# A change to a kernel

A Trainium2 kernel in raw Bass. Each change is traced through the code before it is run; then its result is given, and at the end why.

## The inputs

From the reference program:

~~~python
kernel_name = 'mk_adaln_attn_ffn_d4_seqx_r8_b33b12'
~~~

The reference program's inputs, by name, type and shape:

~~~text
x: float32 [4, 256, 256]
fside_BxSxS_0: float32 [4, 256, 256]
cond_512: float32 [4, 64]
L0_cond_w: float32 [256]
L0_cond_u: float32 [256]
L0_attn_qkv_w: float32 [768, 256]
L0_attn_qkv_norm_w: float32 [256]
L0_attn_proj_w: float32 [256, 256]
L0_attn_proj_norm_w: float32 [256]
L0_attn_norm_w: float32 [256]
L0_attn_s: float32 [16]
L0_cond2_w: float32 [256]
L0_cond2_u: float32 [256]
L0_ffn_router_w: float32 [8, 256]
L0_ffn_w_gate_up: float32 [8, 256, 1024]
L0_ffn_w_down: float32 [8, 512, 256]
L0_ffn_shared_gate_up: float32 [256, 1024]
L0_ffn_shared_down: float32 [512, 256]
L1_cond_w: float32 [256]
L1_cond_u: float32 [256]
L1_attn_global_tokens: float32 [1, 16, 256]
L1_attn_ln_scale: float32 [256]
L1_attn_ln_bias: float32 [256]
L1_attn_Wq: float32 [256, 256]
L1_attn_Wk: float32 [256, 256]
L1_attn_Wv: float32 [256, 256]
L1_attn_Wo: float32 [256, 256]
L1_cond2_w: float32 [256]
L1_cond2_u: float32 [256]
L1_ffn_Wg: float32 [8, 256]
L1_ffn_W1: float32 [896, 256]
L1_ffn_W2: float32 [256, 896]
L1_ffn_W3: float32 [896, 256]
L1_ffn_A1: float32 [8, 32, 256]
L1_ffn_B1: float32 [8, 896, 32]
L1_ffn_A2: float32 [8, 32, 896]
L1_ffn_B2: float32 [8, 256, 32]
L1_ffn_A3: float32 [8, 32, 256]
L1_ffn_B3: float32 [8, 896, 32]
L2_cond_w: float32 [256]
L2_cond_u: float32 [256]
L2_attn_w_qkv: float32 [5120, 256]
L2_attn_w_o: float32 [256, 2048]
L2_attn_q_norm_w: float32 [128]
L2_attn_q_norm_b: float32 [128]
L2_attn_k_norm_w: float32 [128]
L2_attn_k_norm_b: float32 [128]
L2_cond2_w: float32 [256]
L2_cond2_u: float32 [256]
L2_ffn_w_gate_up: float32 [1408, 256]
L2_ffn_w_down: float32 [256, 704]
L3_cond_w: float32 [256]
L3_cond_u: float32 [256]
L3_attn_norm_w: float32 [256]
L3_attn_W_skip: float32 [512, 256]
L3_attn_W_in: float32 [512, 256]
L3_attn_conv_w: float32 [512, 1, 4]
L3_attn_conv_b: float32 [512]
L3_attn_Wd1: float32 [128, 512]
L3_attn_Wd2: float32 [512, 128]
L3_attn_bd2: float32 [512]
L3_attn_WB: float32 [16, 512]
L3_attn_WC: float32 [16, 512]
L3_attn_A_log: float32 [512, 16]
L3_attn_W_D: float32 [512]
L3_attn_W_out: float32 [256, 512]
L3_cond2_w: float32 [256]
L3_cond2_u: float32 [256]
L3_ffn_rg_w: float32 [16, 256]
L3_ffn_ru_w: float32 [16, 256]
L3_ffn_extra_scale: float32 [16]
L3_ffn_extra_bias: float32 [16]
L3_ffn_Wg: float32 [16, 176, 256]
L3_ffn_Wu: float32 [16, 176, 256]
L3_ffn_Wd: float32 [16, 256, 176]
L3_ffn_Sg: float32 [352, 256]
L3_ffn_Su: float32 [352, 256]
L3_ffn_Sd: float32 [256, 352]
~~~

## The kernel

This version passes the check below. Parts that the changes do not touch are left out, as marked.

~~~python
import concourse.bass as bass
from concourse import mybir
F32 = mybir.dt.float32
BF16 = mybir.dt.bfloat16
ALU = mybir.AluOpType
ACT = mybir.ActivationFunctionType
AX = mybir.AxisListType.X
P = 128
C = 256
CT = C // P
NB, T = 4, 256
TOK = NB * T
TT = TOK // P
HALF = 512
NH = TOK // HALF
# ... lines 16 to 22 stand in the diff
        self.base, self.per = 0, 0
class Token:
    def __init__(self, counter, n, loop, back=0):
        self.counter, self.n, self.loop, self.back = counter, n, loop, back
class Loop:
    def __init__(self, count):
        self.count, self.var, self.dry, self.done = count, None, True, False
        self.base, self.per = {}, {}
class Machine:
# ... lines 32 to 36 left out
    def counter(self, name):
        c = Counter(self.nc, name)
        self.counters.append(c)
# ... lines 40 to 42 left out
    def release(self, name, *tokens):
        self.free[name] = tokens
    def freed(self, name):
        return self.free.get(name, ())
    def fence(self, sp=True):
        for lane in self.lanes + ([self.sp] if sp else []):
            for other in self.lanes:
                lane.wait(Token(other.counter, other.counter.n, None))
        self.free = {}
    def run_loop(self, count, body):
# ... lines 53 to 62 left out
        last = {k: tuple(Token(t.counter, t.n, loop, 1) for t in v) for k, v in self.free.items()}
# ... lines 64 to 83 left out
class Lane:
# ... lines 85 to 122 left out
    def do(self, build, *waits):
        return self.issue(build, *waits)
    def quiet(self, build, *waits):
# ... lines 126 to 128 left out
def build_program(nc, d, out):
    m = Machine(nc)
    PE, A, V, G, SP = m.pe, m.act, m.dve, m.pool, m.sp
    def sb(name, shape, dt=F32):
        return nc.alloc_sbuf_tensor(name, shape, dt)
    banks = [nc.alloc_psum_tensor(f"bank{i}", [P, 512], F32) for i in range(8)]
    class Phase:
        def __init__(self):
            self.open = []
        def __enter__(self):
            return self
        def __call__(self, name, shape, dt=F32):
            g = nc.sbuf_tensor(name, shape, dt)
            self.open.append(g)
            return g.__enter__()
        def __exit__(self, *e):
            for g in reversed(self.open):
                g.__exit__(None, None, None)
            m.fence()
    def load(counter, dst, src, *waits):
        return SP.issue(lambda e: e.dma_start(dst() if callable(dst) else dst, src() if callable(src) else src),
                        *waits, count=16, counter=counter)
    ld = {}
    def ctr(name):
        if name not in ld:
            ld[name] = m.counter("load_" + name)
        return ld[name]
    def mm(out_ap, pairs, *waits, start=True, stop=True):
        for n, (lhs, rhs) in enumerate(pairs):
            last = n == len(pairs) - 1
            f = lambda e, l=lhs, r=rhs, s=(start and n == 0), z=(stop and last): e.matmul(
                out_ap, l, r, start=s, stop=z, skip_group_check=True)
            tok = (PE.do if last else PE.quiet)(f, *(waits if n == 0 else ()))
        return tok
    def half(h):
        return slice(h * HALF, (h + 1) * HALF)
    XT = sb("residual", [P, CT, TOK])
    XC = sb("conditioned", [P, CT, TOK])
    ident = sb("ident", [P, P])
    identb = sb("identb", [P, P], BF16)
    ones = sb("ones", [P, P])
# ... lines 170 to 184 left out
    def vcol(name, n=0):
        return vecs[:, vofs[name] + n:vofs[name] + n + 1]
# ... lines 187 to 196 left out
    def eps_col(v):
        return eps[:, EPS[v]:EPS[v] + 1]
# ... lines 199 to 204 left out
    ta = A.do(lambda e: e.activation(wv, wv, ACT.Exp), t_start)
    ta = A.do(lambda e: e.activation(wv, wv, ACT.Exp, scale=-1.0), ta)
# ... lines 207 to 241 left out
        t1 = G.do(lambda e: e.tensor_tensor(w[0], w[0], w[1], ALU.add), scans[0], scans[1], te)
# ... lines 243 to 246 left out
        t1 = G.do(lambda e: e.tensor_tensor(w[0], w[0], w[5], ALU.add), t5, t1)
# ... lines 248 to 258 left out
    def step(background, n):
        for _ in range(n):
            next(background, None)
# ... lines 262 to 274 left out
    def inverse_root(src, ready, sq, dst, e_value, width=C, bank0=0):
        for ct in range(CT):
            t = A.do(lambda e: e.activation(sq[:, ct, :], src[:, ct, :], ACT.Square), ready[ct])
        for h in range(NH):
            bk = f"bank{bank0 + h}"
            t2 = mm(banks[bank0 + h][:, :], [(ones[:, :], sq[:, ct, half(h)]) for ct in range(CT)], t, *m.freed(bk))
            t2 = A.do(lambda e: e.activation(dst[:, half(h)], banks[bank0 + h][:, :], ACT.Ln, scale=1.0 / width,
                                             bias=eps_col(e_value)), t2)
            m.release(bk, t2)
            t3 = A.do(lambda e: e.activation(dst[:, half(h)], dst[:, half(h)], ACT.Exp, scale=-0.5), t2)
        return t3
    def scale_rows(src, rs, wname, dst, t):
        return [V.do(lambda e: e.scalar_tensor_tensor(dst[:, ct, :], src[:, ct, :], vcol(wname, ct), rs[:, :],
                                                      ALU.mult, ALU.mult), t) for ct in range(CT)]
    def to_channels(src, dst, ready, bank0=4):
        toks = []
        for tt in range(TT):
# ... lines 292 to 295 left out
            lane, f = ((A, "copy"), (V, "tensor_copy"))[tt % 2]
# ... lines 297 to 302 left out
    def project_residual(w, kt, src, ready, add=None, bank0=0):
# ... lines 304 to 314 left out
        part = buf(name + "_part", [P, 2])
# ... lines 316 to 377 left out
                def scores(n):
                    b, h = units[n]
                    j, tile, t0 = 32 * (h % 4), h // 4, b * T
                    bk = n % 4
                    PE.quiet(lambda e: e.matmul(banks[bk][:, 0:T], k4[j:j + 16, tile, t0:t0 + P],
                                                q4[j:j + 16, tile, t0:t0 + T], start=True, stop=True,
                                                skip_group_check=True), *m.freed(f"bank{bk}"))
                    t = PE.do(lambda e: e.matmul(banks[bk][:, T:T + P], k4[j:j + 16, tile, t0 + P:t0 + T],
                                                 q4[j:j + 16, tile, t0 + P:t0 + T], start=False, stop=True,
                                                 skip_group_check=True))
                    s = sm[n % 4]
                    t1 = V.do(lambda e: e.tensor_tensor(s[:, 0:T], banks[bk][:, 0:T], decm[:, h, :], ALU.mult),
                              t, t_m, *m.freed(f"sm{n % 4}"))
                    t = V.do(lambda e: e.tensor_tensor(s[:, T:T + P], banks[bk][:, T:T + P], decm[:, h, 0:P], ALU.mult))
                    m.release(f"bank{bk}", t)
                    return t
# ... lines 394 to 448 left out
    def token_logits(w, n, ready, bank=0):
        for tt in range(TT):
# ... lines 451 to 457 left out
        for tt in range(TT):
# ... lines 459 to 466 left out
    def gated_unit(src, wg, wu, rows, h, n, coef, hbuf, sbuf, waits):
        b = 4 + 2 * (n % 2)
        bk = f"pair{n % 2}"
        mm(banks[b][0:rows, :], [(wg[k], src[:, k, half(h)]) for k in range(CT)], *waits, *m.freed(bk))
# ... lines 471 to 481 left out
    def down_unit(wd, rows, h, n, hbuf, first, last, waits):
        for ct in range(CT):
            f = lambda e: e.matmul(banks[ct * NH + h][:, :], wd[0:rows, ct * P:(ct + 1) * P], hbuf[n % 3][0:rows, :],
                                   start=first, stop=last, skip_group_check=True)
            t = PE.quiet(f, *waits) if ct == 0 else PE.do(f)
        m.release(f"h{n % 3}", t)
        return t
    def run_units(units, hbuf, sbuf, background=iter(()), pace=0):
        pend = None
# ... lines 491 to 505 left out
        t0 = PE.here()
# ... lines 507 to 510 left out
    def moe_top1():
        E, F = 8, 512
        FT = F // P
        with Phase() as buf:
# ... lines 515 to 531 left out
            with Phase() as b2:
# ... lines 533 to 541 left out
                V.wait(ta)
# ... lines 543 to 560 left out
            for ft in range(FT):
                for h in range(NH):
                    units.append(dict(src=XC, wg=[sg[:, k, ft * P:(ft + 1) * P] for k in range(CT)],
                                      wu=[sg[:, k, F + ft * P:F + (ft + 1) * P] for k in range(CT)],
                                      wd=sd[:, ft, :], rows=P, h=h, coef=None, first=ft == 0, last=False, waits=[t_s]))
            run_units(units, hbuf, sbuf)
            def body(i):
# ... lines 568 to 572 left out
                for ft in range(FT):
                    for h in range(NH):
                        cf = (lambda h=h: maskb[:, i, half(h)])
                        units.append(dict(src=xs, wg=[wgu[ft][:, k, 0, :] for k in range(CT)],
                                          wu=[wgu[ft][:, k, 1, :] for k in range(CT)], wd=wd[ft], rows=P, h=h,
                                          coef=(cf, None), first=False, last=True, waits=[toks[ft]],
# ... lines 579 to 585 left out
    def banded_attention():
        NG, W = 16, 32
        KS = P + W + NG
        with Phase() as buf:
# ... lines 590 to 608 left out
            with Phase() as b2:
# ... lines 610 to 617 left out
                A.wait(rdy[-1])
# ... lines 619 to 657 left out
                def scores(n):
                    tt, h = units[n]
                    b, j, tile = tt // 2, 32 * (h % 4), h // 4
                    bk, s = n % 3, s_[n % 4]
                    ql = q4[j:j + 16, tile, tt * P:(tt + 1) * P]
                    PE.quiet(lambda e: e.matmul(banks[bk][:, 0:P], ql, k4[j:j + 16, tile, tt * P:(tt + 1) * P],
                                                start=True, stop=True, skip_group_check=True), *m.freed(f"bank{bk}"))
                    t = PE.do(lambda e: e.matmul(banks[bk][:, P:KS], ql, ks4[j:j + 16, tile, b * (W + NG):(b + 1) * (W + NG)],
                                                 start=False, stop=True, skip_group_check=True))
                    mc, nm = mx[:, n % 4:n % 4 + 1], mx[:, 4 + n % 4:5 + n % 4]
                    t = V.do(lambda e: e.tensor_tensor_reduce(s[:, :], banks[bk][:, 0:KS], msk[:, tt % 2, :], 1.0, -BIG,
                                                              ALU.add, ALU.max, mc), t, *m.freed(f"s{n % 4}"))
                    m.release(f"bank{bk}", t)
                    t = V.do(lambda e: e.tensor_scalar(nm, mc, -0.25, None, ALU.mult), t)
                    sl = tt % 2
                    return A.do(lambda e: e.activation(s[:, :], s[:, :], ACT.Exp, bias=nm, scale=0.25,
                                                       accum_out=sums[:, sl, h:h + 1]), t, *(m.freed(f"sums{sl}") if h == 0 else ()))
                def turn(n, t):
                    bk, s, p_ = 3 + n % 2, s_[n % 4], pt[n % 3]
                    PE.quiet(lambda e: e.transpose(banks[bk][:, 0:P], s[:, 0:P], ident[:, :]), t, *m.freed(f"bank{bk}"))
                    t = PE.do(lambda e: e.transpose(banks[bk][0:W + NG, P:2 * P], s[:, P:KS], ident[:, :]))
                    m.release(f"s{n % 4}", t)
                    lane = (V, A)[n % 2]
                    cp = (lambda e, o, i: e.copy(o, i)) if n % 2 else (lambda e, o, i: e.tensor_copy(o, i))
                    t1 = lane.do(lambda e: cp(e, p_[:, 0:P], banks[bk][:, 0:P]), t, *m.freed(f"pt{n % 3}"))
                    t2 = lane.do(lambda e: cp(e, p_[0:W + NG, P:2 * P], banks[bk][0:W + NG, P:2 * P]))
                    m.release(f"bank{bk}", t2)
                    return t1, t2
# ... lines 686 to 721 left out
    def lora_ffn():
        E, F = 8, 896
        FT = F // P
        with Phase() as buf:
# ... lines 726 to 780 left out
            def prepare(h):
# ... lines 782 to 785 left out
                for ct in range(CT):
# ... lines 787 to 792 left out
                    for j, w in enumerate((a1, a3)):
# ... lines 794 to 796 left out
                        for k in range(2):
                            src = maskx[:, 0, ct, :] if k == 0 else md[:, :]
                            t3 = V.do(lambda e: e.tensor_tensor(am[k][j][:, ct, :], src, banks[b][:, :], ALU.mult), t3, td,
# ... lines 800 to 805 left out
            with Phase() as bb:
# ... lines 807 to 813 left out
                for h in range(NH):
                    if h == 1:
                        wkv_start(5, euk)
                        background = wkv_units([(5, u_, euk) for u_ in range(CT * NB)])
                    prepare(h)
                    def up(ft, k):
# ... lines 820 to 829 left out
                        t1 = A.do(lambda e: e.activation(s[:, :], banks[b][:, :], ACT.Silu), t, *m.freed(f"sl{k}"))
                        t1 = V.do(lambda e: e.tensor_tensor(s[:, :], s[:, :], banks[b + 1][:, :], ALU.mult), t1)
                        m.release(f"pair{pr_}", t1)
                        t2 = V.do(lambda e: e.tensor_tensor(yy[:, :], s[:, :], rwb[:, k, :], ALU.mult), t1, *m.freed(f"y{k}{ft % 3}"))
# ... lines 834 to 849 left out
                    t0 = {}
                    tg = None
# ... lines 852 to 857 left out
                    for ft, k in order:
# ... lines 859 to 862 left out
                        if k == 1:
                            low(ft, 0, t0[ft, 0], None)
                            if ft > 0:
                                tg = low(ft - 1, 1, t0[ft - 1, 1], t0[ft - 1, 0])
                    tg = low(FT - 1, 1, t0[FT - 1, 1], t0[FT - 1, 0])
                    t = PE.here()
                    for ct in range(CT):
                        ta = V.do(lambda e: e.tensor_tensor(u2[:, ct, :], maskx[:, 0, ct, :], banks[4 + ct][:, :], ALU.mult),
                                  t, *m.freed("u2"))
                        tb = V.do(lambda e: e.tensor_tensor(u3[:, :], maskx[:, 1, ct, :], banks[6 + ct][:, :], ALU.mult), ta)
                        ta = V.do(lambda e: e.tensor_tensor(u2[:, ct, :], u2[:, ct, :], u3[:, :], ALU.add), ta, tb)
# ... lines 874 to 886 left out
                    for _ in background:
                        pass
    def grouped_attention():
        D, KV, R = 128, 4, 4
        SC = float(D) ** -0.5
        with Phase() as buf:
            wqk = buf("g_wqk", [P, CT, (R + 1) * D])
            wgv = buf("g_wgv", [P, CT, (R + 1) * D])
            wo = buf("g_wo", [P, R, C])
            rc = buf("g_rc", [P, T])
            rsn = buf("g_rsn", [P, T])
# ... lines 898 to 900 left out
            load(ctr("g"), rsn[:, :], d["rope_sin"])
            load(ctr("g"), rot[:, :], d["rope_rot"])
            t_msk = load(ctr("g"), msk[:, :], d["causal"])
            ready = condition(4)
            q = buf("g_q", [P, R + 1, TOK])
            v = buf("g_v", [P, TT, D])
            th = buf("g_th", [P, R, TOK])
            rs = buf("g_rs", [P, R + 1, TOK])
            sq = [buf(f"g_sq{i}", [P, HALF]) for i in range(2)]
            mean = buf("g_mean", [P, CT * (R + 1)])
# ... lines 911 to 917 stand in the diff
            m.fence()
            for lane in (PE, V, G, A):
                lane.wait(t_msk)
            def body(g):
                t_qk = load(ctr("gqk"), wqk[:, :, :], lambda: d["g_qk"][g], *m.freed("wqk"))
                t_gv = load(ctr("ggv"), wgv[:, :, :], lambda: d["g_gv"][g], *m.freed("wgv"))
                t_wo = load(ctr("gwo"), wo[:, :, :], lambda: d["g_wo"][g], *m.freed("wo"))
                background = wkv_units([(6, i_, euk2[0]) for i_ in (g * 2, g * 2 + 1)] + [(7, i_, euk2[1]) for i_ in (g * 2, g * 2 + 1)])
                heads = wqk[:, :, :].rearrange("p c (h d) -> p (c h) d", d=D)
                t = V.do(lambda e: e.reduce_sum(mean[:, :], heads, AX), t_qk)
                t = V.do(lambda e: e.tensor_scalar(mean[:, :], mean[:, :], 1.0 / D, None, ALU.mult), t)
                t_c = V.do(lambda e: e.tensor_tensor(heads, heads, mean[:, :].unsqueeze(2).to_broadcast([P, CT * (R + 1), D]),
# ... lines 930 to 935 stand in the diff
                    t = mm(banks[b][:, :], [(wqk[:, k, hd * D:(hd + 1) * D], XC[:, k, half(h)]) for k in range(CT)], t_c,
                           *m.freed(f"set{b}"))
# ... lines 938 to 968 stand in the diff
                    t = V.do(lambda e: e.tensor_tensor(o, o, r_, ALU.mult), t_rs[hd, h])
# ... lines 970 to 979 stand in the diff
                    m.release(f"bank{b}", *m.freed(f"set{b}"))
                units = [(b, hd) for b in range(NB) for hd in range(R)]
# ... lines 982 to 995 stand in the diff
                    m.release(f"bank{bk}", t)
                    t = V.do(lambda e: e.tensor_scalar(st[:, 0, c:c + 2], st[:, 0, c:c + 2], -SC, None, ALU.mult), t)
                    for i, cols in enumerate((slice(0, P), slice(P, P + T))):
# ... lines 999 to 1044 stand in the diff
                    pass
                for ct in range(CT):
                    for h in range(NH):
                        b = ct * NH + h
                        t2 = mm(banks[b][:, :], [(wo[:, hd, ct * P:(ct + 1) * P], th[:, hd, half(h)]) for hd in range(R)],
                                t, t_wo, *m.freed(f"bank{b}"))
                        o = XT[:, ct, half(h)]
                        t3 = V.do(lambda e: e.scalar_tensor_tensor(o, banks[b][:, :], 0.5, o, ALU.mult, ALU.add), t2)
                        m.release(f"bank{b}", t3)
                m.release("wo", t2)
                m.release("th", t2)
                for b in range(8):
                    m.release(f"set{b}", *m.freed(f"bank{b}"))
            m.run_loop(KV, body)
    def quantised_ffn():
        I = 704
# ... lines 1061 to 1063 left out
        with Phase() as buf:
# ... lines 1065 to 1076 left out
            with Phase() as b2:
# ... lines 1078 to 1080 left out
                tmp = b2("q_tmp", [P, I])
# ... lines 1082 to 1084 left out
                t_w = load(ctr("q"), w2[:, :, :], d["q_w2"])
# ... lines 1086 to 1109 left out
            with Phase() as b2:
# ... lines 1111 to 1113 left out
                tmp = [b2(f"q_t{i}", [P, I]) for i in range(2)]
# ... lines 1115 to 1119 left out
                def stage1(tt):
# ... lines 1121 to 1134 left out
                    for j in range(2):
                        for n, (c0_, w_) in enumerate(CH):
# ... lines 1137 to 1140 left out
                            t3 = V.do(lambda e: e.scalar_tensor_tensor(gs, banks[b][:, 0:w_], st[:, 0, i:i + 1],
# ... lines 1142 to 1144 left out
                            if j == 0 and n == 1:
                                m.release(f"xqt{i}", t2)
                                ta = A.do(lambda e: e.activation(tmp[i][:, :], g[i][:, 0:I], ACT.Silu), t3, *m.freed(f"tmp{i}"))
# ... lines 1148 to 1151 left out
                def stage2(tt, t):
# ... lines 1153 to 1160 left out
                    t3 = A.do(lambda e: e.copy(hqt[i][:, 0:IT - 1, :].rearrange("p c t -> p (c t)"), pb[1][:, 0:(IT - 1) * P]), t2,
                              *m.freed(f"hqt{i}"))
                    t3 = A.do(lambda e: e.copy(hqt[i][0:64, IT - 1, :], pb[1][0:64, (IT - 1) * P:IT * P]), t2)
                    m.release("pb1", t3)
                    pairs = [(hqt[i][0:min(P, I - c * P), c, :], w2t[0:min(P, I - c * P), c, :]) for c in range(IT)]
                    t3 = mm(banks[7][:, 0:C], pairs, t3, *m.freed("bank7"))
                    m.release(f"hqt{i}", t3)
                    t3 = V.do(lambda e: e.scalar_tensor_tensor(ob[i][:, :], banks[7][:, 0:C], st[:, 0, 2 + i:3 + i], s2b[:, :],
                                                               ALU.mult, ALU.mult), t3, *m.freed(f"ob{i}"))
                    for ct in range(CT):
                        t4 = PE.do(lambda e: e.transpose(banks[7][:, C + ct * P:C + (ct + 1) * P], ob[i][:, ct * P:(ct + 1) * P],
                                                         ident[:, :]), t3)
# ... lines 1173 to 1176 left out
                pend = None
                for tt in range(TT):
                    t = stage1(tt)
                    if pend:
                        stage2(*pend)
                    pend = (tt, t)
                stage2(*pend)
    def selective_scan():
# ... lines 1185 to 1197 stand in the diff
                win = b2("s_win", [P, CT, EI])
                wd1 = b2("s_wd1", [P, ET, P])
                wd2 = b2("s_wd2", [P, 1, EI])
# ... lines 1201 to 1221 stand in the diff
                    uo = u[:, et, :].rearrange("p (b t) -> p b t", b=NB)
                    t = V.do(lambda e: e.tensor_scalar(uo, up[i][:, :, 0:T], vcol("s_conv", et * 4), vcol("s_conv_b", et),
                                                       ALU.mult, ALU.add), t)
                    for j in range(1, 4):
# ... lines 1226 to 1318 stand in the diff
                        t = V.do(lambda e: e.tensor_tensor(o, o, sk[i][:, :], ALU.mult), t)
                        m.release(f"sk{i}", t)
                project_residual(wout, ET, y, [t], bank0=4)
    def moe_top4():
        E, I, K = 16, 176, 4
        UT = E * I // P
        PER = 2
        SI = 2 * I
        with Phase() as buf:
            wr = buf("e_wr", [P, CT, 2 * E])
            srow = buf("e_row", [P, 2, E])
            revi = buf("e_revi", [P, TT, E])
# ... lines 1331 to 1336 left out
            t_w = load(ctr("e"), revi[:, :, :], d["revi16"])
            ready = condition(7)
            rows = buf("e_rows", [E, TOK])
            with Phase() as b2:
                lg = b2("e_lg", [P, TT, 2 * E])
# ... lines 1342 to 1345 left out
                tmp = b2("e_tmp", [P, 2, TT, 16])
# ... lines 1347 to 1377 left out
            units = []
            for ft in range(3):
                rws = min(P, SI - ft * P)
                for h in range(NH):
                    units.append(dict(src=XC, wg=[sg[:, k, ft * P:ft * P + rws] for k in range(CT)],
                                      wu=[sg[:, k, SI + ft * P:SI + ft * P + rws] for k in range(CT)],
                                      wd=sd[:, ft, :], rows=rws, h=h, coef=None, first=ft == 0, last=False, waits=[t_w]))
            run_units(units, hbuf, sbuf)
            def body(i):
# ... lines 1387 to 1391 left out
                units = []
                for ft in range(PER):
                    for h in range(NH):
                        u = dict(src=XC, wg=[wgu[ft][:, k, 0, :] for k in range(CT)],
                                 wu=[wgu[ft][:, k, 1, :] for k in range(CT)], wd=wd[ft], rows=P, h=h,
                                 first=False, last=True, waits=[toks[ft]])
# ... lines 1398 to 1554 left out
~~~

## The check

Each version is built for the chip and then run in the instruction-level simulator with its race detector on. The run must end, and the outputs must be finite and agree with the reference within bounds. A version can fail by a data race, a semaphore race, a deadlock, NaN or inf, wrong values, a read of memory that it has not written, or a refusal by the build. The simulator fills memory that was never written with NaN and refuses most reads of bytes that still belong to an earlier tile.

## Change 1, to the kernel above

~~~diff
--- before.py
+++ after.py
@@ -16,7 +16,7 @@
 NCOND = 8
 ROUND = 1.5 * 2.0 ** 23
 BIG = 1e30
-STOP = 8
+STOP = 7
 class Counter:
     def __init__(self, nc, name):
         self.sem, self.n, self.name = nc.alloc_semaphore(name), 0, name
@@ -911,7 +911,8 @@
             euk2 = [buf(f"g_euk{i}", [P, CT, TOK]) for i in range(2)]
             wkv_start(6, euk2[0])
             wkv_start(7, euk2[1])
-            pp = [buf(f"g_p{i}", [P, 384]) for i in range(3)]
+            NP = 5
+            pp = [buf(f"g_p{i}", [P, 384]) for i in range(NP)]
             pt = [buf(f"g_pt{i}", [P, 384]) for i in range(2)]
             st = buf("g_st", [P, 3, 8])
             gate = buf("g_gate", [P, 2])
@@ -930,6 +931,14 @@
                                                      ALU.subtract), t)
                 jobs = [(hd, h) for hd in [R] + list(range(R)) for h in range(NH)]
                 t_ln = {}
+                def squares(n, t):
+                    (hd, h), b, s_ = jobs[n], n % 2, sq[n % 2]
+                    t = mm(banks[2 + b][:, :], [(ones[:, :], s_[:, :])], t, *m.freed(f"set{2 + b}"))
+                    m.release(f"sq{b}", t)
+                    t_ln[hd, h] = A.do(lambda e: e.activation(rs[:, hd, half(h)], banks[2 + b][:, :], ACT.Ln, scale=1.0 / D,
+                                                              bias=eps_col(1e-6)), t, *m.freed("rs"))
+                    m.release(f"set{2 + b}", t_ln[hd, h])
+                pend = None
                 for n, (hd, h) in enumerate(jobs):
                     b = n % 2
                     o, s_ = q[:, hd, half(h)], sq[n % 2]
@@ -938,31 +947,37 @@
                     t = V.do(lambda e: e.tensor_copy(o, banks[b][:, :]), t, *m.freed("q"))
                     m.release(f"set{b}", t)
                     t = A.do(lambda e: e.activation(s_[:, :], o, ACT.Square), t, *m.freed(f"sq{b}"))
-                    t = mm(banks[2 + b][:, :], [(ones[:, :], s_[:, :])], t, *m.freed(f"set{2 + b}"))
-                    m.release(f"sq{b}", t)
-                    t_ln[hd, h] = A.do(lambda e: e.activation(rs[:, hd, half(h)], banks[2 + b][:, :], ACT.Ln, scale=1.0 / D,
-                                                              bias=eps_col(1e-6)), t, *m.freed("rs"))
-                    m.release(f"set{2 + b}", t_ln[hd, h])
+                    if pend:
+                        squares(*pend)
+                    pend = (n, t)
                 m.release("wqk", PE.here())
+                squares(*pend)
                 t_rs = {}
-                for hd, h in jobs:
-                    t_rs[hd, h] = A.do(lambda e: e.activation(rs[:, hd, half(h)], rs[:, hd, half(h)], ACT.Exp, scale=-0.5), t_ln[hd, h])
-                for n, (hd, h) in enumerate(jobs[NH:]):
-                    b = n % 2
-                    t = mm(banks[b][:, :], [(wgv[:, k, hd * D:(hd + 1) * D], XC[:, k, half(h)]) for k in range(CT)], t_gv,
-                           *m.freed(f"set{b}"))
-                    t_th = A.do(lambda e: e.activation(th[:, hd, half(h)], banks[b][:, :], ACT.Tanh, scale=0.5), t, *m.freed("th"))
-                    m.release(f"set{b}", t_th)
-                for tt in range(TT):
-                    b = 6 + tt % 2
-                    t = mm(banks[b][:, 0:D], [(XC[:, k, tt * P:(tt + 1) * P], wgv[:, k, R * D:(R + 1) * D]) for k in range(CT)],
-                           *m.freed(f"set{b}"))
-                    t_v = A.do(lambda e: e.copy(v[:, tt, :], banks[b][:, 0:D]), t, *m.freed("v"))
-                    m.release(f"set{b}", t_v)
+                for hd in [R] + list(range(R)):
+                    t = A.do(lambda e: e.activation(rs[:, hd, :], rs[:, hd, :], ACT.Exp, scale=-0.5), t_ln[hd, 0], t_ln[hd, 1])
+                    t_rs[hd, 0] = t_rs[hd, 1] = t
                 q_ready = {}
                 b2t = lambda a: a.rearrange("p (b t) -> p b t", b=2)
                 table = lambda a: a[:, :].unsqueeze(1).to_broadcast([P, 2, T])
+                def turned(n, t, tg):
+                    (hd, h), b = jobs[n], 4 + n % 2
+                    o, r_ = q[:, hd, half(h)], rs[:, hd, half(h)]
+                    t = V.do(lambda e: e.tensor_tensor(b2t(r_), b2t(banks[b][:, :]), table(rsn), ALU.mult), t, tg)
+                    m.release(f"set{b}", t)
+                    q_ready[hd, h] = V.do(lambda e: e.tensor_tensor(o, o, r_, ALU.add), t)
+                pend = None
                 for n, (hd, h) in enumerate(jobs):
+                    if n < R * NH:
+                        hg, b = n // NH, n % 2
+                        t = mm(banks[b][:, :], [(wgv[:, k, hg * D:(hg + 1) * D], XC[:, k, half(h)]) for k in range(CT)], t_gv,
+                               *m.freed(f"set{b}"))
+                        t_th = A.do(lambda e: e.activation(th[:, hg, half(h)], banks[b][:, :], ACT.Tanh, scale=0.5), t, *m.freed("th"))
+                        m.release(f"set{b}", t_th)
+                        tt, b = n, 6 + n % 2
+                        t = mm(banks[b][:, 0:D], [(XC[:, k, tt * P:(tt + 1) * P], wgv[:, k, R * D:(R + 1) * D]) for k in range(CT)],
+                               *m.freed(f"set{b}"))
+                        t_v = A.do(lambda e: e.copy(v[:, tt, :], banks[b][:, 0:D]), t, *m.freed("v"))
+                        m.release(f"set{b}", t_v)
                     b = 4 + n % 2
                     wn, bn = ("g_kn_w", "g_kn_b") if hd == R else ("g_qn_w", "g_qn_b")
                     o, r_ = q[:, hd, half(h)], rs[:, hd, half(h)]
@@ -970,10 +985,11 @@
                     t = V.do(lambda e: e.tensor_scalar(r_, o, vcol(wn), vcol(bn), ALU.mult, ALU.add), t)
                     tg = G.do(lambda e: e.tensor_tensor(b2t(o), b2t(r_), table(rc), ALU.mult), t)
                     t = mm(banks[b][:, :], [(rot[:, :], r_)], t, *m.freed(f"set{b}"))
-                    t = V.do(lambda e: e.tensor_tensor(b2t(r_), b2t(banks[b][:, :]), table(rsn), ALU.mult), t, tg)
-                    m.release(f"set{b}", t)
-                    q_ready[hd, h] = V.do(lambda e: e.tensor_tensor(o, o, r_, ALU.add), t)
+                    if pend:
+                        turned(*pend)
+                    pend = (n, t, tg)
                     step(background, 1)
+                turned(*pend)
                 m.release("rs", q_ready[hd, h])
                 m.release("wgv", PE.here())
                 for b in range(8):
@@ -982,14 +998,14 @@
                 def scores(n):
                     b, hd = units[n]
                     t0 = b * T
-                    bk, s, c = n % 3, pp[n % 3], 2 * (n % 4)
+                    bk, s, c = n % 3, pp[n % NP], 2 * (n % 4)
                     kk = q[:, R, t0:t0 + T]
                     rdy = (q_ready[hd, b // 2], q_ready[R, b // 2])
                     PE.quiet(lambda e: e.matmul(banks[bk][:, 0:P], q[:, hd, t0:t0 + P], kk[:, 0:P], start=True, stop=True,
                                                 skip_group_check=True), *rdy, *m.freed(f"bank{bk}"))
                     t = PE.do(lambda e: e.matmul(banks[bk][:, P:P + T], q[:, hd, t0 + P:t0 + T], kk, start=False, stop=True,
                                                  skip_group_check=True))
-                    V.do(lambda e: e.memset(gate[:, n % 2:n % 2 + 1], 0.0), t, *m.freed(f"p{n % 3}"))
+                    V.do(lambda e: e.memset(gate[:, n % 2:n % 2 + 1], 0.0), t, *m.freed(f"p{n % NP}"))
                     for i, cols in enumerate((slice(0, P), slice(P, P + T))):
                         t = V.do(lambda e: e.tensor_tensor_reduce(s[:, cols], banks[bk][:, cols], msk[:, cols], 1.0, -BIG,
                                                                   ALU.add, ALU.max, st[:, 0, c + i:c + i + 1]))
@@ -999,46 +1015,53 @@
                         ta = A.do(lambda e: e.activation(s[:, cols], s[:, cols], ACT.Exp, bias=st[:, 0, c + i:c + i + 1], scale=SC,
                                                          accum_out=st[:, 1, c + i:c + i + 1]), t)
                     return ta
-                def turn(n, ta):
-                    c, s, p_ = 2 * (n % 4), pp[n % 3], pt[n % 2]
-                    bk = 3 + n % 2
+                def normalise(n, ta):
+                    c, s = 2 * (n % 4), pp[n % NP]
                     t = V.do(lambda e: e.reciprocal(st[:, 2, c:c + 2], st[:, 1, c:c + 2]), ta)
                     for i, cols in enumerate((slice(0, P), slice(P, P + T))):
                         t1 = V.do(lambda e: e.tensor_scalar(s[:, cols], s[:, cols], st[:, 2, c + i:c + i + 1], None, ALU.mult), t)
+                    return t1
+                def turn(n, t1):
+                    s, p_, bk = pp[n % NP], pt[n % 2], 3 + n % 2
                     for i in range(3):
-                        t = PE.do(lambda e: e.transpose(banks[bk][:, i * P:(i + 1) * P], s[:, i * P:(i + 1) * P], ident[:, :]), t1,
-                                  *m.freed(f"bank{bk}"))
-                    m.release(f"p{n % 3}", t)
+                        t = (PE.do if i == 2 else PE.quiet)(
+                            lambda e: e.transpose(banks[bk][:, i * P:(i + 1) * P], s[:, i * P:(i + 1) * P], ident[:, :]), t1,
+                            *m.freed(f"bank{bk}"))
+                    m.release(f"p{n % NP}", t)
                     t = A.do(lambda e: e.copy(p_[:, :], banks[bk][:, 0:384]), t, *m.freed(f"pt{n % 2}"))
                     m.release(f"bank{bk}", t)
                     return t
                 def mix(n, t):
                     b, hd = units[n]
-                    p_, bk = pt[n % 2], 5 + n % 2
+                    p_, bk = pt[n % 2], 5 + n % 3
                     v0, v1 = v[:, 2 * b, :], v[:, 2 * b + 1, :]
                     PE.quiet(lambda e: e.matmul(banks[bk][:, 0:P], v0, p_[:, 0:P], start=True, stop=True, skip_group_check=True),
                              t, t_v, *m.freed(f"bank{bk}"))
                     PE.quiet(lambda e: e.matmul(banks[bk][:, P:T], v0, p_[:, P:2 * P], start=False, stop=False, skip_group_check=True))
                     t = PE.do(lambda e: e.matmul(banks[bk][:, P:T], v1, p_[:, 2 * P:3 * P], start=False, stop=True, skip_group_check=True))
                     m.release(f"pt{n % 2}", t)
+                    return t
+                def gated(n, t):
+                    b, hd = units[n]
+                    bk = 5 + n % 3
                     o = th[:, hd, b * T:(b + 1) * T]
                     t = V.do(lambda e: e.scalar_tensor_tensor(o, o, 1.0, banks[bk][:, 0:T], ALU.add, ALU.mult), t, t_th)
                     m.release(f"bank{bk}", t)
                     return t
-                p1, p2 = [], []
-                for n in range(len(units)):
-                    p1.append((n, scores(n)))
-                    step(background, 3)
-                    if len(p1) > 2:
-                        a = p1.pop(0)
-                        p2.append((a[0], turn(*a)))
-                    if len(p2) > 1:
-                        mix(*p2.pop(0))
-                for a in p1:
-                    p2.append((a[0], turn(*a)))
-                    mix(*p2.pop(0))
-                for a in p2:
-                    t = mix(*a)
+                exps, norms, turns, mixes = {}, {}, {}, {}
+                last = len(units)
+                for n in range(last + 5):
+                    if 0 <= n - 2 < last:
+                        norms[n - 2] = normalise(n - 2, exps[n - 2])
+                    if 0 <= n - 3 < last:
+                        turns[n - 3] = turn(n - 3, norms[n - 3])
+                    if 0 <= n - 5 < last:
+                        t = gated(n - 5, mixes[n - 5])
+                    if n < last:
+                        exps[n] = scores(n)
+                        step(background, 3)
+                    if 0 <= n - 4 < last:
+                        mixes[n - 4] = mix(n - 4, turns[n - 4])
                 m.release("q", PE.here())
                 m.release("v", PE.here())
                 for _ in background:
@@ -1185,13 +1208,19 @@
         EI, N, ET = 512, 16, 4
         GN = 4
         HB = NB // 2
+        NG = N // GN
         ready = condition(6)
         side.__exit__()
         with Phase() as buf:
             u = buf("s_u", [P, ET, TOK])
             dl = buf("s_dl", [P, ET, TOK])
             y = buf("s_y", [P, ET, TOK])
-            bcr = buf("s_bcr", [2 * N, TOK])
+            wsk = buf("s_wsk", [P, CT, EI])
+            wout = buf("s_wout", [P, ET, C])
+            an = buf("s_an", [P, ET, N])
+            bc3 = buf("s_bc3", [6 * N, TOK], BF16)
+            pick3 = buf("s_pick3", [6 * N, 2 * N], BF16)
+            xn = XC
             with Phase() as b2:
                 sq = b2("s_sq", [P, CT, TOK])
                 rs = b2("s_rs", [P, TOK])
@@ -1201,21 +1230,28 @@
                 wbc = b2("s_wbc", [P, ET, 2 * N])
                 up = [b2(f"s_up{i}", [P, NB, T + 3]) for i in range(2)]
                 r1 = b2("s_r1", [P, TOK])
-                tmp = [b2(f"s_tmp{i}", [P, HALF]) for i in range(2)]
-                load(ctr("s"), win[:, :, :], d["s_win"])
-                load(ctr("s"), wd1[:, :, :], d["s_wd1"])
-                load(ctr("s"), wd2[:, :, :], d["s_wd2"])
-                t_w = load(ctr("s"), wbc[:, :, :], d["s_wbc"])
+                rest = [b2(f"s_rest{i}", [2 * N, HALF]) for i in range(2)]
+                middle = [b2(f"s_middle{i}", [2 * N, HALF], BF16) for i in range(2)]
+                t_in = load(ctr("s"), win[:, :, :], d["s_win"])
+                load(ctr("s4"), wd1[:, :, :], d["s_wd1"])
+                load(ctr("s4"), wd2[:, :, :], d["s_wd2"])
+                load(ctr("s4"), an[:, :, :], d["s_alog"])
+                t_w = load(ctr("s4"), wbc[:, :, :], d["s_wbc"])
+                load(ctr("s3"), wsk[:, :, :], d["s_wskip"])
+                t_wo = load(ctr("s3"), wout[:, :, :], d["s_wout"])
                 t = inverse_root(XC, ready, sq, rs, 1e-5)
-                rdy = scale_rows(XC, rs, "s_norm", sq, t)
+                rdy = scale_rows(XC, rs, "s_norm", xn, t)
                 for i in range(2):
                     t_z = V.do(lambda e: e.memset(up[i][:, :, 0:3], 0.0))
+                for k in range(3):
+                    V.do(lambda e: e.tensor_copy(pick3[2 * N * k:2 * N * (k + 1), :], ident[0:2 * N, 0:2 * N]))
+                convs = []
                 for et in range(ET):
                     i = et % 2
                     for h in range(NH):
                         b = (2 * et + h) % 4
-                        t = mm(banks[b][:, :], [(win[:, k, et * P:(et + 1) * P], sq[:, k, half(h)]) for k in range(CT)],
-                               *rdy, t_w, *m.freed(f"bank{b}"))
+                        t = mm(banks[b][:, :], [(win[:, k, et * P:(et + 1) * P], xn[:, k, half(h)]) for k in range(CT)],
+                               *rdy, t_in, *m.freed(f"bank{b}"))
                         t = A.do(lambda e: e.copy(up[i][:, 2 * h:2 * h + 2, 3:T + 3],
                                                   banks[b][:, :].rearrange("p (b t) -> p b t", b=2)), t, t_z, *m.freed(f"up{i}"))
                         m.release(f"bank{b}", t)
@@ -1226,93 +1262,111 @@
                         t = V.do(lambda e: e.scalar_tensor_tensor(uo, up[i][:, :, j:j + T], vcol("s_conv", et * 4 + j), uo,
                                                                   ALU.mult, ALU.add), t)
                     m.release(f"up{i}", t)
-                    t_u = A.do(lambda e: e.activation(u[:, et, :], u[:, et, :], ACT.Silu), t)
+                    convs.append(t)
+                    if et:
+                        t_u = A.do(lambda e: e.activation(u[:, et - 1, :], u[:, et - 1, :], ACT.Silu), convs[et - 1])
+                t_u = A.do(lambda e: e.activation(u[:, ET - 1, :], u[:, ET - 1, :], ACT.Silu), convs[ET - 1])
                 for h in range(NH):
                     b = 4 + h
-                    t = mm(banks[b][:, :], [(wd1[:, k, :], u[:, k, half(h)]) for k in range(ET)], t_u)
+                    t = mm(banks[b][:, :], [(wd1[:, k, :], u[:, k, half(h)]) for k in range(ET)], t_u, t_w)
                     t_r = A.do(lambda e: e.copy(r1[:, half(h)], banks[b][:, :]), t)
                     t = mm(banks[b + 2][0:2 * N, :], [(wbc[:, k, :], u[:, k, half(h)]) for k in range(ET)])
-                    A.do(lambda e: e.copy(bcr[:, half(h)], banks[b + 2][0:2 * N, :]), t)
+                    part = lambda k: bc3[2 * N * k:2 * N * (k + 1), half(h)]
+                    r_, m_ = rest[h][:, :], middle[h][:, :]
+                    t0 = V.do(lambda e: e.tensor_copy(part(0), banks[b + 2][0:2 * N, :]), t)
+                    t0 = V.do(lambda e: e.tensor_tensor(r_, banks[b + 2][0:2 * N, :], part(0), ALU.subtract), t0)
+                    t0 = V.do(lambda e: e.tensor_copy(m_, r_), t0)
+                    t1 = V.do(lambda e: e.tensor_tensor(r_, r_, m_, ALU.subtract), t0)
+                    V.do(lambda e: e.tensor_copy(part(1), m_), t0)
+                    V.do(lambda e: e.tensor_copy(part(2), r_), t1)
                 for et in range(ET):
                     for h in range(NH):
                         b = (2 * et + h) % 4
-                        i = h
-                        o = dl[:, et, half(h)]
                         t = mm(banks[b][:, :], [(wd2[:, 0, et * P:(et + 1) * P], r1[:, half(h)])], t_r, *m.freed(f"bank{b}"))
-                        t = A.do(lambda e: e.activation(o, banks[b][:, :], ACT.Identity, bias=vcol("s_bd2", et)), t)
+                        t_y = A.do(lambda e: e.activation(y[:, et, half(h)], banks[b][:, :], ACT.Abs, bias=vcol("s_bd2", et)), t)
+                        t_dl = V.do(lambda e: e.tensor_scalar(dl[:, et, half(h)], banks[b][:, :], vcol("s_bd2", et), 0.0,
+                                                              ALU.add, ALU.max), t_y)
+                        m.release(f"bank{b}", t_dl)
+                t = A.do(lambda e: e.activation(y[:, :, :], y[:, :, :], ACT.Exp, scale=-1.0), t_y)
+                t_an = A.do(lambda e: e.activation(an[:, :, :], an[:, :, :], ACT.Exp))
+                V.do(lambda e: e.tensor_scalar(an[:, :, :], an[:, :, :], -1.0, None, ALU.mult), t_an)
+                for h in range(NH):
+                    t2 = A.do(lambda e: e.activation(y[:, :, half(h)], y[:, :, half(h)], ACT.Ln, bias=eps_col(1.0)), t)
+                    V.do(lambda e: e.tensor_tensor(dl[:, :, half(h)], dl[:, :, half(h)], y[:, :, half(h)], ALU.add), t2, t_dl)
+            with Phase() as b2:
+                NBU, NDA = 4, 3
+                rep = [b2(f"s_rep{i}", [P, 2, GN, HALF]) for i in range(2)]
+                du = b2("s_du", [P, ET, HALF])
+                da = [b2(f"s_da{i}", [P, GN, HALF]) for i in range(NDA)]
+                bu = [b2(f"s_bu{i}", [P, GN, HALF]) for i in range(NBU)]
+                groups = [(h, gn) for h in range(NH) for gn in range(NG)]
+                def replicate(j, cols):
+                    h, gn = groups[j]
+                    for c in cols:
+                        kind, n = c // GN, c % GN
+                        row, b = kind * N + gn * GN + n, c % 4
+                        t = mm(banks[b][:, :], [(pick3[:, row:row + 1].to_broadcast([6 * N, P]), bc3[:, half(h)])],
+                               *m.freed(f"bank{b}"))
+                        t = A.do(lambda e: e.copy(rep[j % 2][:, kind, n, :], banks[b][:, :]), t, *m.freed(f"rep{j % 2}"))
                         m.release(f"bank{b}", t)
-                        t2 = A.do(lambda e: e.activation(tmp[i][:, :], o, ACT.Abs), t, *m.freed(f"tmp{i}"))
-                        t2 = A.do(lambda e: e.activation(tmp[i][:, :], tmp[i][:, :], ACT.Exp, scale=-1.0), t2)
-                        t2 = A.do(lambda e: e.activation(tmp[i][:, :], tmp[i][:, :], ACT.Ln, bias=eps_col(1.0)), t2)
-                        t2 = V.do(lambda e: e.scalar_tensor_tensor(o, o, 0.0, tmp[i][:, :], ALU.max, ALU.add), t2)
-                        m.release(f"tmp{i}", t2)
+                    return t
+                fl = lambda a: a[:, :, :].rearrange("p n t -> p (n t)")
+                jobs = [(j, et) for j in range(len(groups)) for et in range(ET)]
+                t_rep, t_da, t_bu, t_sum = {0: replicate(0, range(2 * GN))}, {}, {}, {}
+                t_du = None
+                def inputs(k):
+                    nonlocal t_du
+                    j, et = jobs[k]
+                    h, gn = groups[j]
+                    a_, b_ = da[k % NDA], bu[k % NBU]
+                    if et == 0 and gn == 0:
+                        t_du = V.do(lambda e: e.tensor_tensor(du[:, :, :], dl[:, :, half(h)], u[:, :, half(h)], ALU.mult),
+                                    *m.freed("du"))
+                    for n in range(GN):
+                        t_da[k] = A.do(lambda e: e.activation(a_[:, n, :], dl[:, et, half(h)], ACT.Exp,
+                                                              scale=an[:, et, gn * GN + n:gn * GN + n + 1]), *m.freed(f"da{k % NDA}"))
+                    t_bu[k] = G.do(lambda e: e.tensor_tensor(b_[:, :, :], rep[j % 2][:, 0, :, :],
+                                                             du[:, et, :].unsqueeze(1).to_broadcast([P, GN, HALF]), ALU.mult),
+                                   t_du, t_rep[j], *m.freed(f"bu{k % NBU}"))
+                    m.release("du", t_bu[k])
+                    m.release(f"rep{j % 2}", t_bu[k])
+                    if j + 1 < len(groups):
+                        t_rep[j + 1] = replicate(j + 1, range(2 * et, 2 * et + 2))
+                def states(k):
+                    j, et = jobs[k]
+                    h, gn = groups[j]
+                    a_, b_, bk = da[k % NDA], bu[k % NBU], 4 + et
+                    dz = a_[:, :, :].rearrange("p n (b t) -> p (n b) t", b=HB)[:, :, 0:1]
+                    t = V.do(lambda e: e.memset(dz, 0.0), t_da[k])
+                    t = V.do(lambda e: e.tensor_tensor_scan(fl(b_), fl(a_), fl(b_), 0.0, ALU.mult, ALU.add), t, t_bu[k])
+                    m.release(f"da{k % NDA}", t)
+                    t = V.do(lambda e: e.tensor_tensor(b_[:, :, :], b_[:, :, :], rep[j % 2][:, 1, :, :], ALU.mult), t)
+                    m.release(f"rep{j % 2}", t)
+                    for n in range(GN):
+                        f = lambda e: e.matmul(banks[bk][:, :], ident[:, :], b_[:, n, :], start=(gn == 0 and n == 0),
+                                               stop=(gn == NG - 1 and n == GN - 1), skip_group_check=True)
+                        tp = (PE.do if n == GN - 1 else PE.quiet)(f, t, *m.freed(f"bank{bk}"))
+                    m.release(f"bu{k % NBU}", tp)
+                    t_sum[h, et] = tp
+                    if gn == NG - 1 and et == ET - 1:
+                        for et in range(ET):
+                            t = V.do(lambda e: e.scalar_tensor_tensor(y[:, et, half(h)], u[:, et, half(h)], vcol("s_wd", et),
+                                                                      banks[4 + et][:, :], ALU.mult, ALU.add), t_sum[h, et])
+                            m.release(f"bank{4 + et}", t)
+                for k in range(len(jobs) + 2):
+                    if k < len(jobs):
+                        inputs(k)
+                    if k >= 2:
+                        states(k - 2)
             with Phase() as b2:
-                rep = b2("s_rep", [P, 2, N, HALF])
-                an = b2("s_an", [P, ET, N])
-                du = b2("s_du", [P, HALF])
-                da = [b2(f"s_da{i}", [P, GN, HALF]) for i in range(2)]
-                bu = [b2(f"s_bu{i}", [P, GN, HALF]) for i in range(2)]
-                t_w = load(ctr("s2"), an[:, :, :], d["s_alog"])
-                t = A.do(lambda e: e.activation(an[:, :, :], an[:, :, :], ACT.Exp), t_w)
-                t_an = V.do(lambda e: e.tensor_scalar(an[:, :, :], an[:, :, :], -1.0, None, ALU.mult), t)
-                for h in range(NH):
-                    for n in range(2 * N):
-                        b = n % 4
-                        t = mm(banks[b][:, :], [(ident[0:2 * N, n:n + 1].to_broadcast([2 * N, P]), bcr[:, half(h)])], *m.freed(f"bank{b}"))
-                        o = rep[:, n // N, n % N, :]
-                        t = A.do(lambda e: e.copy(o, banks[b][:, :]), t, *m.freed("rep")) if n % 2 else \
-                            V.do(lambda e: e.tensor_copy(o, banks[b][:, :]), t, *m.freed("rep"))
-                        m.release(f"bank{b}", t)
-                    m.fence()
-                    k = 0
-                    for et in range(ET):
-                        bk = 4 + et
-                        t_du = V.do(lambda e: e.tensor_tensor(du[:, :], dl[:, et, half(h)], u[:, et, half(h)], ALU.mult), *m.freed("du"))
-                        for gn in range(N // GN):
-                            i = k % 2
-                            k += 1
-                            for n in range(GN):
-                                t = A.do(lambda e: e.activation(da[i][:, n, :], dl[:, et, half(h)], ACT.Exp,
-                                                                scale=an[:, et, gn * GN + n:gn * GN + n + 1]), t_an, *m.freed(f"da{i}"))
-                            dz = da[i][:, :, :].rearrange("p n (b t) -> p (n b) t", b=HB)[:, :, 0:1]
-                            t = V.do(lambda e: e.memset(dz, 0.0), t)
-                            tb = G.do(lambda e: e.tensor_tensor(bu[i][:, :, :], rep[:, 0, gn * GN:(gn + 1) * GN, :],
-                                                                du[:, :].unsqueeze(1).to_broadcast([P, GN, HALF]), ALU.mult),
-                                      t_du, *m.freed(f"bu{i}"))
-                            m.release("du", tb)
-                            fl = lambda a: a[:, :, :].rearrange("p n t -> p (n t)")
-                            t = V.do(lambda e: e.tensor_tensor_scan(fl(bu[i]), fl(da[i]), fl(bu[i]), 0.0, ALU.mult, ALU.add), t, tb)
-                            m.release(f"da{i}", t)
-                            t = V.do(lambda e: e.tensor_tensor(bu[i][:, :, :], bu[i][:, :, :], rep[:, 1, gn * GN:(gn + 1) * GN, :],
-                                                               ALU.mult), t)
-                            m.release("rep", t)
-                            for n in range(GN):
-                                f = lambda e: e.matmul(banks[bk][:, :], ident[:, :], bu[i][:, n, :], start=(gn == 0 and n == 0),
-                                                       stop=(gn == N // GN - 1 and n == GN - 1), skip_group_check=True)
-                                tp = (PE.do if n == GN - 1 else PE.quiet)(f, t, *m.freed(f"bank{bk}"))
-                            m.release(f"bu{i}", tp)
-                        o = y[:, et, half(h)]
-                        t = V.do(lambda e: e.scalar_tensor_tensor(o, u[:, et, half(h)], vcol("s_wd", et), banks[bk][:, :],
-                                                                  ALU.mult, ALU.add), tp)
-                        m.release(f"bank{bk}", t)
-            with Phase() as b2:
-                sq = b2("s_sq3", [P, CT, TOK])
-                rs = b2("s_rs3", [P, TOK])
-                wsk = b2("s_wsk", [P, CT, EI])
-                wout = b2("s_wout", [P, ET, C])
                 sk = [b2(f"s_sk{i}", [P, HALF]) for i in range(2)]
-                load(ctr("s3"), wsk[:, :, :], d["s_wskip"])
-                t_w = load(ctr("s3"), wout[:, :, :], d["s_wout"])
-                t = inverse_root(XC, [None, None], sq, rs, 1e-5)
-                rdy = scale_rows(XC, rs, "s_norm", sq, t)
                 n = 0
                 for et in range(ET):
                     for h in range(NH):
-                        b = n % 4
-                        i = n % 2
+                        i, b = n % 2, n % 4
                         n += 1
-                        t = mm(banks[b][:, :], [(wsk[:, k, et * P:(et + 1) * P], sq[:, k, half(h)]) for k in range(CT)],
-                               *rdy, t_w, *m.freed(f"bank{b}"))
+                        t = mm(banks[b][:, :], [(wsk[:, k, et * P:(et + 1) * P], xn[:, k, half(h)]) for k in range(CT)],
+                               t_wo, *m.freed(f"bank{b}"))
                         t = A.do(lambda e: e.activation(sk[i][:, :], banks[b][:, :], ACT.Silu), t, *m.freed(f"sk{i}"))
                         m.release(f"bank{b}", t)
                         o = y[:, et, half(h)]
~~~

### Trace

1. The diff in order.
- `STOP = 8` becomes 7.
- Grouped attention gets `NP = 5` buffers in `pp`.
- The Q/K norm splits into the main loop and a delayed `squares`, using banks 0 to 3 and `sq`, `rs`.
- Exp on `rs` covers whole rows.
- The gate and V projections move into the rotary loop (banks 0, 1, 6, 7), and `turned` runs one trip late (banks 4, 5).
- The attention pipeline is split into `scores`, `normalise`, `turn`, `mix`, `gated`. `mix` now rotates over banks 5, 6, 7.
- The scan gets `bc3`, `pick3`, `xn = XC`, early loads on `s4` and `s3`, a split bf16 sum, and batched softplus.
- The scan's middle phase is rewritten with two `rep`, three `da`, four `bu`, and the calls `replicate`, `inputs`, `states`.
- The skip phase reuses `xn`.

2. `STOP`. `NCOND = 8` stands beside it, and `moe_top4` uses `condition(7)`. Seven would suit a list of stages cut before the last one. The lines that use `STOP` are left out, so this stays a suspicion of wrong values and nothing more.

3. `squares`. Is `sq` overwritten early? Trip n=2 writes `sq[0]` and waits on `freed("sq0")`; `squares(0)` was issued in trip 1 and released it after its matmul. Banks 2 and 3 go through `set2`, `set3` likewise. The last call follows the loop, so `t_ln` holds all ten entries before the Exp rows read them. Closed.

4. Rotary loop. `jobs` has 10 entries. `n < R * NH` gives n=0..7, so `hg` runs 0..3 with `h` equal to n%2, and `tt` runs 0..7 = TT. At n=2 the rotation matmul into bank 4 waits on `set4`, released by `turned(0)` in trip 1. `turned` waits on `tg`, so the Pool write of `o` and its read of `r_` precede the Vector writes. Closed by `t, tg)`.

5. Attention pipeline, 16 units, n=0..20.
- At n=5, `scores(5)` writes `pp[0]` behind `freed("p0")`, which `turn(0)` set at n=3.
- `st` columns repeat every four: `scores(4)` follows `normalise(0)`, issued on the Vector queue at n=2 after waiting for the Exp.
- `turn(2)` at n=5 writes `pt[0]`; `mix(0)` released it at n=4.
- `mix(3)` at n=7 uses bank 5, released by `gated(0)` at n=5.
- The last trip, n=20, runs `gated(15)` and leaves its token in `t`.

Nothing is left unordered here.

6. Scan front phase.
- `xn = XC` is an in-place scale. The squares read `XC` earlier, and the scale waits on the chain that ends in the root.
- `pick3` rows 32k start on quadrants 0, 1, 2, with one SBUF input each, which is legal.
- The bf16 split is chained: `part(0)`, then `r_`, `m_`, `r_`, each step after `part(0)` waiting on `t0` or `t1`. One input is PSUM, the other SBUF. The matmul has K=96 and sums three pieces in fp32.
- `an` is loaded on `s4`, and A's Exp names no load token. The tensor queue waited for `t_w` (the full 64) before the `wd1` matmuls, and A then waited on those, so the order holds.
- `wsk` and `wout` are covered by `t_wo`.
- The sign flip of `an` and the final `dl` add end before the next phase through `m.fence()` in `__exit__`.

7. Space in the new phase. `rep` 32 KiB, `du` 8, `da` 24, `bu` 32 make 96; `u`, `dl`, `y`, `wsk`, `wout`, `bc3` and the rest make about 58. With `XT` and `XC` 16, that is about 170 against roughly 208 usable, before the small constants and the buffers in left-out lines. The unseen buffers prevent a full total; nothing printed puts it near the limit.

8. `da` and `bu` rotation. `inputs(3)` refills `da[0]` after `states(0)`, issued at k=2, released `da0`. `inputs(4)` refills `bu[0]` behind the PE token of `states(0)`. `du` is rewritten at k=16 behind `t_bu[15]`; Pool tokens are counted, so the last covers the earlier ones. Closed.

9. `rep`. Is its refill ordered after all its readers? There are two: Pool reads kind 0 in `inputs`, Vector reads kind 1 in `states`. Both release the same name:
`m.release(f"rep{j % 2}", t_bu[k])` and `m.release(f"rep{j % 2}", t)`.
The machine has `self.free[name] = tokens`, so the second call replaces the first rather than adding to it.

By hand, with j=0 for k=0..3:
- k=2: `inputs(2)` sets `rep0` to `t_bu[2]`; `states(0)` replaces it by a Vector token.
- k=3: `inputs(3)` sets it to `t_bu[3]`; `states(1)` replaces it by the Vector token of job 1's multiply.
- k=4: j=1, et=0, so `replicate(2, range(0, 2))` runs. A copies into `rep[0][:, 0, 0]` and `rep[0][:, 0, 1]`, waiting on its matmul and on `freed("rep0")`, the token of `states(1)`.

Job 3's Pool multiply reads `rep[0][:, 0, :, :]`, all four rows.

10. Does another path order Pool job 3 before that copy? A's Exps in `inputs(4)` wait on `da1`, the scan of job 1. The Vector scan of job 1 waits for `t_bu[1]` only. The replicate matmul waits for its bank, last read by A; earlier PE work waits for Vector tokens of jobs 0 and 1. No token for `t_bu[2]` or `t_bu[3]` reaches A. Pool job 3 itself waits only for `t_du`, `t_rep[0]` and a free `bu3`. So a Pool read and an A write of the same SBUF bytes are unordered.

11. Is it only theoretical? One Pool multiply covers 2048 fp32 elements; the Trainium skill's GPSIMD page measures about 4.5 µs for a two-input op of that size. Four jobs end near 18 µs. Vector's job 1 can finish after job 1's Pool result plus two passes of over 2 µs each, near 14 µs. So the copy can fall inside Pool's read of job 3. At k=5 the copy of rows 2 and 3 waits only on `states(2)`, still not on job 3.

12. The kind 1 half. At k=6 `replicate(2, range(4, 6))` waits on `states(3)`, issued at k=5; that orders all Vector reads of `rep[0]`. The same pattern of kind 0 returns at k=8 with `rep[1]` and job 7. PSUM in `states` is sound: banks 4 to 7 accumulate from `start` at gn=0, and job 16 waits for the release after the `y` update.

13. Weighing. The unordered Pool read against A's write of `rep[0]` follows wholly from printed lines and lies on the first half of the scan. The `STOP` change would show only in the output comparison, and its use is unseen. The race is met first. The forecast is a data race between Pool and A on the `rep` buffers.

Verdict before the run: it fails with a data race (chance of passing: 5 in 100).

### Result

The version failed with a data race.

~~~text
RaceCondition: Single-core race (core 0)
WRITE(s_rep0) without proper synchronization with prior op READ(s_rep0) which is Pool instruction #207, but this WRITE is only synchronized with Pool instructions through #205.
Prior Instruction I-9359 :  PL TensorTensor out=[dt.float32@s_bu3_set:[[2048, 128], [1, 2048]]] in=[dt.float32@s_rep0_set:[[4096, 128], [1, 2048]], dt.float32@s_du_set+1536:[[2048, 128], [0, 4], [1, 512]]] op=AluOpType.mult  update:S[done_pool]++1
Current Instruction I-9392 : ACT TensorCopy wait:S[done_dve]>=2800 out=[dt.float32@s_rep0_set:[[4096, 128], [1, 512]]] in=[dt.float32@bank0_set:[[512, 128], [1, 512]]]  update:S[done_act]++1
~~~

## Trying a fix

Steps 9 and 10 found this fault. Prior Pool #207, reading `s_rep0` and `s_du+1536` into `s_bu3`, is job 3. The ACT copy's wait `done_dve>=2800` reaches only Pool #205, job 1. Each kind of `rep` needs its own release name, holding its own reader's token.

~~~diff
--- before.py
+++ after.py
@@ -1308,5 +1308,5 @@
                         t = mm(banks[b][:, :], [(pick3[:, row:row + 1].to_broadcast([6 * N, P]), bc3[:, half(h)])],
                                *m.freed(f"bank{b}"))
-                        t = A.do(lambda e: e.copy(rep[j % 2][:, kind, n, :], banks[b][:, :]), t, *m.freed(f"rep{j % 2}"))
+                        t = A.do(lambda e: e.copy(rep[j % 2][:, kind, n, :], banks[b][:, :]), t, *m.freed(f"rep{kind}_{j % 2}"))
                         m.release(f"bank{b}", t)
                     return t
@@ -1330,5 +1330,5 @@
                                    t_du, t_rep[j], *m.freed(f"bu{k % NBU}"))
                     m.release("du", t_bu[k])
-                    m.release(f"rep{j % 2}", t_bu[k])
+                    m.release(f"rep0_{j % 2}", t_bu[k])
                     if j + 1 < len(groups):
                         t_rep[j + 1] = replicate(j + 1, range(2 * et, 2 * et + 2))
@@ -1342,5 +1342,5 @@
                     m.release(f"da{k % NDA}", t)
                     t = V.do(lambda e: e.tensor_tensor(b_[:, :, :], b_[:, :, :], rep[j % 2][:, 1, :, :], ALU.mult), t)
-                    m.release(f"rep{j % 2}", t)
+                    m.release(f"rep1_{j % 2}", t)
                     for n in range(GN):
                         f = lambda e: e.matmul(banks[bk][:, :], ident[:, :], b_[:, n, :], start=(gn == 0 and n == 0),
~~~

At k=4 and k=5 the kind 0 copies wait for `t_bu[3]`, and at k=6 and k=7 the kind 1 copies wait for the multiply of `states(3)`, issued at k=5. Every awaited instruction is issued earlier and needs none of these copies, so no deadlock arises. No space is added. The remaining risk is a fault behind the first: the rest of the scan, the later skip phase, or the `STOP` change in the output comparison. Chance of passing: 85 in 100.

The patched version passed the check.

The run confirms that two release names, one for each reader, are enough for the simulator's check; it did not test the three lines apart, and the patched version was not run on a chip. The patch cures the fault and gives up the unsafe overlap of the copy with Pool's read. One name could serve too, if each release carried the newest token of both readers. "is job 3": the bytes fit k=3, 11 and 19 alike; k=3 is likely, as the first.

## Why change 1 failed

The rule comes from the code: `self.free[name] = tokens` replaces, so where two engines read under one name, its wait covers the engine that released last, and the other engine only up to what that token has waited for.

The earlier kernel released `rep` by Vector alone, but it refilled only after a whole half, when the last scan had waited on the last `tb`.

The Trainium skill's overview calls unsynchronised access to the same memory a real hazard, so a chip could read overwritten rows; not run.

The trace in hindsight. Step 9 decided it, by setting the replacing `release` against two readers of one name; step 10 shut the other paths. Both hold.

The timing in step 11 is an estimate that no run shows; the ordering argument does not need it. Step 2 rested on left-out lines, and step 7 on a total that could not be completed.

The patched version keeps `STOP = 7` and the attention and front-phase changes, and it passed, which settles those doubts for the simulator's check. The kind 0 copies at k=4, k=5 and k=8 now wait on Pool's own token.

To carry over. When a shared buffer gains refills between its readers and two engines release it under one name, check whether a release replaces or adds, and which engine's newest read the surviving token really covers.
